# A change to a kernel

A Trainium2 kernel in raw Bass. Each change is traced through the code before it is run; then its result is given, and at the end why.

## The inputs

From the reference program:

~~~python
kernel_name = 'mk_gnn_ffn_d2_gnn_r32_84ba40'
~~~

The reference program's inputs, by name, type and shape:

~~~text
x: float32 [3125, 256]
src: int32 [50000]
dst: int32 [50000]
edge_attr_3: float32 [50000, 3]
edge_weight: float32 [50000]
L0_gnn_weight: float32 [256, 256]
L0_gnn_learnable_diag: float32 [256]
L0_gnn_bias: float32 [256]
L0_ffn_gate_w: float32 [256, 16]
L0_ffn_gate_b: float32 [16]
L0_ffn_w1: float32 [16, 256, 512]
L0_ffn_b1: float32 [16, 512]
L0_ffn_w2: float32 [16, 512, 256]
L0_ffn_b2: float32 [16, 256]
L0_ffn_gamma: float32 [256]
L0_ffn_beta: float32 [256]
L1_gnn_W: float32 [256, 256]
L1_gnn_a_src: float32 [8, 32]
L1_gnn_a_dst: float32 [8, 32]
L1_gnn_edge_W: float32 [256, 3]
L1_gnn_edge_b: float32 [256]
L1_gnn_bias: float32 [256]
L1_ffn_W1: float32 [256, 1024]
L1_ffn_b1: float32 [1024]
L1_ffn_Wg: float32 [1024, 8]
L1_ffn_bg: float32 [8]
L1_ffn_Wd: float32 [8, 1024, 256]
L1_ffn_bd: float32 [8, 256]
~~~

## The kernel

This version passes the check below. Parts that the changes do not touch are left out, as marked.

~~~python
import concourse.bass as bass
from concourse import mybir
from concourse.alu_op_type import AluOpType as ALU
from contextlib import ExitStack, contextmanager
F32 = mybir.dt.float32
I32 = mybir.dt.int32
BF16 = mybir.dt.bfloat16
ACT = mybir.ActivationFunctionType
AX = mybir.AxisListType.X
P = 128
N = 3125
C = 256
KC = C // P
NT = (N + P - 1) // P
NPAD = NT * P
E = 50000
EP, EJ = 125, 400
# ... lines 18 to 24 left out
H, D = 8, 32
E0, F0 = 16, 512
E1, F1 = 8, 1024
FC0, FC1 = F0 // P, F1 // P
S0 = (2 * NPAD + E0 * (P - 1)) // P
S1 = (NPAD + E1 * (P - 1)) // P
# ... lines 31 to 33 left out
BG = 4
# ... lines 35 to 41 left out
        self.eng, self.sem, self.base, self.n = eng, sem, 0, 0
# ... lines 43 to 46 left out
    def turn(self, i, per):
        self.start, self.per = (self.base + self.n if not hasattr(self, "start") else self.start), per
        self.base, self.n = self.start + i * per, 0
# ... lines 50 to 53 left out
class Pool_:
    def __init__(self, nc, ctx, tag):
        self.nc, self.ctx, self.tag = nc, ctx, tag
    def sb(self, name, shape, dt=F32):
        return self.ctx.enter_context(self.nc.sbuf_tensor(f"{self.tag}_{name}", shape, dt))
    def ps(self, name, shape, dt=F32):
        return self.ctx.enter_context(self.nc.psum_tensor(f"{self.tag}_{name}", shape, dt))
    def sem(self, name):
        sem = self.nc.alloc_semaphore(f"{self.tag}_{name}")
        self.ctx.callback(spent.append, sem)
        return sem
# ... lines 65 to 69 left out
def bc(ap, at, n):
    shape = list(ap.shape)
    ap = ap.unsqueeze(at)
    return ap.broadcast_to(shape[:at] + [n] + shape[at:])
# ... lines 74 to 86 left out
        def _(pool):
            nc.gpsimd.iota(cst["iota"][:], pattern=[[1, P]], base=0, channel_multiplier=0,
                           allow_small_or_imprecise_dtypes=True).then_inc(s_pool, 1)
            nc.gpsimd.iota(ip[:], pattern=[[0, 1]], base=0, channel_multiplier=1,
                           allow_small_or_imprecise_dtypes=True).then_inc(s_pool, 1)
        @block.vector
        def _(dve):
            link = Chain(dve, s_chain)
            dve.wait_ge(s_pool, 2)
            link(nc.vector.tensor_scalar(cst["lower"][:], cst["iota"][:], ip[:, 0:1], None, ALU.is_gt))
            link(nc.vector.tensor_scalar(cst["ident"][:], cst["iota"][:], ip[:, 0:1], None, ALU.is_equal))
            link(nc.vector.tensor_copy(cst["identb"][:], cst["ident"][:]))
            link(nc.vector.memset(cst["ones"][:], 1.0))
# ... lines 100 to 113 left out
    ends, base, cmp, at, start = (w[m] for m in ("ends", "base", "cmp", "at", "start"))
# ... lines 115 to 129 left out
    count, before = a.sb("count", [P, 2, K]), a.sb("before", [P, K])
    src, dst, nxt = (a.sb(m, [P, EJ], I32) for m in ("src", "dst", "nxt"))
    ew, attr, part, down = a.sb("ew", [P, EJ]), a.sb("attr", [P, EJ, 3]), a.sb("part", [P, EJ], I32), a.sb("down", [P, EJ])
# ... lines 133 to 135 left out
    wide = [a.sb(f"wide{k}", [P, 2, P]) for k in range(3)]
# ... lines 137 to 143 left out
    turned, pos_ps, row_ps = a.ps("turned", [P, 512]), a.ps("pos", [P, 512]), [a.ps(f"row{k}", [P, 512]) for k in range(2)]
    s_chain, s_count, s_sums, s_fill, s_tail, s_rec = (a.sem(m) for m in ("chain", "count", "sums", "fill", "tail", "rec"))
    s_edge, s_over, s_act, s_std, s_wide, s_row, s_seen = (
        a.sem(m) for m in ("edge", "over", "act", "std", "wide", "row", "seen"))
    s_wn, s_bias, s_turned, s_enc, s_zero, s_split, s_out = (
        a.sem(m) for m in ("wn", "bias", "turned", "enc", "zero", "split", "out"))
    s_src, s_dst, s_in, s_next, s_falls, s_fell, s_clear, s_keys, s_of, s_pos, s_none = (
        a.sem(m) for m in ("src", "dst", "in", "next", "falls", "fell", "clear", "keys", "of", "pos", "none"))
# ... lines 152 to 266 left out
                last = nc.tensor.transpose(turned[0:3, o * P:(o + 1) * P], wn[:, o, :], cst["ident"][:])
# ... lines 268 to 273 left out
                last = nc.tensor.matmul(pos_ps[:EP, 0:EJ], cst["ident"][:EP, 0:EP], seen[:EP, k, :],
                                        start=(k == 0), stop=(k == K - 1))
# ... lines 276 to 321 left out
    part, digit, pos = a.sb("part", [P, EJ], I32), a.sb("digit", [P, EJ]), a.sb("pos", [P, EJ], I32)
    before, count, total, base = (a.sb(m, [P, NT]) for m in ("before", "count", "total", "base"))
# ... lines 324 to 327 left out
    s_chain, s_count, s_sums, s_back, s_begin = (a.sem(m) for m in ("chain", "count", "sums", "back", "begin"))
# ... lines 329 to 370 left out
        def _(pe):
            with guarded(pe, only_if):
                for d, (shift, K) in enumerate(digits):
                    pe.wait_ge(s_count, d + 1)
                    nc.tensor.matmul(below_ps[:, 0:K], cst["lower"][:EP, :], count[:EP, 0:K], start=True, stop=True)
                    nc.tensor.matmul(total_ps[:, 0:K], cst["ones"][:EP, :], count[:EP, 0:K], start=True, stop=True).then_inc(s_sums, 1)
# ... lines 377 to 391 left out
        def _(sp):
            with guarded(sp, only_if):
                for d in range(len(digits)):
                    for s in range(2):
                        sp.wait_ge(s_free[s], (d + 1) * turns * 16 * B)
                    if d + 1 < len(digits):
                        sp.dma_start(rec[:EP], table[0:E].rearrange("(p j) r -> p j r", p=EP)).then_inc(s_back, 16)
                        sp.wait_ge(s_back, 16 * (d + 1))
def message_rows(nc, a, A, cst, n, tab1, starts, buckets, gbs, dump, mtab, etab, segtab, ix1, penn, wts, s_w1, s_wts,
                 x, mean, scale, agg):
    H8 = H
    RO, RL, ES, SR = 4, 7, 8, 3 * BG
    RS, late, AHEAD = RO + RL, E0 // 2, 3
# ... lines 405 to 424 left out
     s_line, s_seg, s_back, s_isend, s_cnt, s_penn, s_clear, s_lines) = (a.sem(m) for m in (
         "chain", "ix", "hot", "turned", "hott", "eth", "mm", "rw", "id", "go", "fields", "rcb", "rct", "place", "prep",
         "line", "seg", "back", "isend", "cnt", "penn", "clear", "lines"))
    s_shift, s_n, s_agg, s_here, s_sum, s_took, s_bias = (
        a.sem(m) for m in ("shift", "n", "agg", "here", "sum", "took", "bias"))
    s_rows = [a.sem(f"rows{s}") for s in range(RS)]
    s_tile, s_free = [a.sem(f"tile{s}") for s in range(8)], [a.sem(f"free{s}") for s in range(RS)]
    s_store, s_segst = [a.sem(f"store{s}") for s in range(ES)], [a.sem(f"segst{s}") for s in range(2)]
    rows = sorted1[:].rearrange("p g (q r) -> p g q r", r=8)
# ... lines 434 to 436 left out
        at = groups(t)
# ... lines 438 to 570 left out
                V.tensor_tensor(x[:, i, :], x[:, i, :], wts["bi"][:], ALU.add).then_inc(s_bias, 1)
# ... lines 572 to 750 left out
TURNS = NT // TB
HW = H * (D + 1)
HR = C + H
HN = C + H
HP = C + 2 * H
# ... lines 756 to 761 left out
    row_broadcast(sp, wts["bi"][:], A["L0_gnn_bias"], sem)
# ... lines 763 to 769 left out
class Norm:
# ... lines 771 to 777 left out
    def stats(self, link, V, i, row):
        link(V.bn_stats(self.st[:, i, :], row))
    def variance(self, link, V, c):
        at = self.of(c)
# ... lines 782 to 790 left out
        at = self.of(c)
# ... lines 792 to 794 left out
        at = self.of(c)
        dve.wait_ge(self.s_std, c + 1)
        link(V.reciprocal(self.t0[:, at], self.t0[:, at]))
    def apply(self, V, i, to, row):
        return V.tensor_scalar(to, row, self.mean[:, i:i + 1], self.t0[:, i:i + 1], ALU.subtract, ALU.mult)
def nodes0(nc, a, cst, wts, s_wts, x, n, agg, ntab, logits):
    two = range(2)
    xs, xt = [a.sb(f"xs{s}", [P, C]) for s in two], [a.sb(f"xt{s}", [P, C]) for s in two]
    nn, xg = [a.sb(f"nn{s}", [P, TB, C]) for s in two], [a.sb(f"xg{s}", [P, C]) for s in two]
    p_t, p_o, p_g = ([a.ps(f"{m}{s}", [P, 512]) for s in two] for m in ("p_t", "p_o", "p_g"))
    p_l, p_b = a.ps("p_l", [P, 512]), a.ps("p_b", [P, 512])
    norm = Norm(a, "norm")
    s_chain, s_dg, s_xs, s_t, s_xt, s_o, s_up, s_n, s_g, s_xg, s_l, s_took, s_b, s_b1 = (a.sem(m) for m in (
        "chain", "dg", "xs", "t", "xt", "o", "up", "n", "g", "xg", "l", "took", "b", "b1"))
    s_store = [a.sem(f"store{s}") for s in two]
    AHEAD, BEHIND = 2, 8
    with nc.Block() as block:
        @block.sync
        def _(sp):
            for c in range(TURNS):
                sp.wait_ge(s_n, (c + 1) * TB)
                sp.dma_start(ntab[c * TB * P:(c + 1) * TB * P].rearrange("(t p) c -> p t c", p=P),
                             nn[c % 2][:]).then_inc(s_store[c % 2], 16)
            for k in two:
                sp.wait_ge(s_store[k], 16 * ((TURNS - k + 1) // 2))
        @block.vector
        def _(dve):
# ... lines 822 to 832 left out
            def normalized(c):
                norm.scale(dve, link, V, c)
                if c >= 2:
                    dve.wait_ge(s_store[c % 2], 16 * (c // 2))
                    dve.wait_ge(s_g, (c - 1) * TB)
                for b in range(TB):
                    norm.apply(V, c * TB + b, nn[c % 2][:, b, :], x[:, c * TB + b, :]).then_inc(s_n, 1)
# ... lines 840 to 860 left out
        def _(pe):
            T = nc.tensor
            def turn(i):
                pe.wait_ge(s_xs, i + 1)
                if i >= 2:
                    pe.wait_ge(s_xt, i - 1)
                for k in range(KC):
                    last = T.transpose(p_t[i % 2][:, k * P:(k + 1) * P], xs[i % 2][:, k * P:(k + 1) * P], cst["ident"][:])
                last.then_inc(s_t, 1)
# ... lines 870 to 963 left out
            def _(act):
                act.wait_ge(s_arg, 1)
                to = top[1] if ranks == 2 else logits
                nc.scalar.activation(to[:], to[:], ACT.Exp).then_inc(s_exp, 1)
def route(nc, a, cst, keys, ranks, K, S, experts, gather_at, scatter_at, first_load=None):
    J = ranks * NT
# ... lines 970 to 972 left out
    before, count, groups, ends, base = (a.sb(m, [P, K]) for m in ("before", "count", "groups", "ends", "base"))
    ti, posf, posi, part = a.sb("ti", [P, K], I32), a.sb("posf", [P, J]), a.sb("posi", [P, J], I32), a.sb("part", [P, J], I32)
# ... lines 975 to 980 left out
    at, late = a.sb("at", [P, S]), a.sb("late", [P, S])
    below_ps, total_ps, p_code = a.ps("below", [P, 512]), a.ps("total", [P, 512]), a.ps("p_code", [P, 512])
    s_pool, s_chain, s_count, s_sums, s_hot, s_code = (a.sem(m) for m in ("pool", "chain", "count", "sums", "hot", "code"))
    with nc.Block() as block:
        @block.gpsimd
        def _(pool):
            nc.gpsimd.iota(column[:], pattern=[[1, J]], base=0, channel_multiplier=0,
                           allow_small_or_imprecise_dtypes=True).then_inc(s_pool, 1)
            nc.gpsimd.iota(spare[:], pattern=[[P, S]], base=ranks * NPAD, channel_multiplier=1,
                           allow_small_or_imprecise_dtypes=True).then_inc(s_pool, 1)
        @block.sync
        def _(sp):
            if first_load is not None:
                first_load(sp)
        @block.vector
        def _(dve):
# ... lines 997 to 1021 left out
            for i in range(PARTS):
# ... lines 1023 to 1028 left out
                V.tensor_tensor(hot[i % 2][:], bc(cst["iota"][:], 1, JP), bc(lane[:, js], 2, P), ALU.is_equal).then_inc(s_hot, 1)
# ... lines 1030 to 1043 left out
        def _(pe):
            pe.wait_ge(s_count, 1)
            nc.tensor.matmul(below_ps[:, 0:K], cst["lower"][:], count[:], start=True, stop=True)
            nc.tensor.matmul(total_ps[:, 0:K], cst["ones"][:], count[:], start=True, stop=True).then_inc(s_sums, 1)
            for i in range(PARTS):
                pe.wait_ge(s_hot, i + 1)
                for j in range(JP):
                    last = nc.tensor.matmul(p_code[:, 0:3 * S], hot[i % 2][:, j, :], code[i % 2][:, j].rearrange("p k s -> p (k s)"),
# ... lines 1052 to 1059 stand in the diff
    xt, ht = [a.sb(f"xt{s}", [P, C]) for s in two], [a.sb(f"ht{s}", [P, FC, P]) for s in two]
    turned, y = [a.ps(f"turned{s}", [P, 512]) for s in two], [a.ps(f"y{s}", [P, 512]) for s in two]
    hidden = [a.ps(f"hidden{s}", [P, HB * 512]) for s in two]
# ... lines 1063 to 1076 stand in the diff
            def gather(t):
                if t >= RS:
                    pool.wait_ge(s_turned, t - RS + 1)
                    pool.sem_inc(s_go, 1)
# ... lines 1081 to 1113 stand in the diff
            for s in slots:
                pool.wait_ge(s_out[s], 16 * ((tiles - s + RS - 1) // RS))
        @block.vector
        def _(dve):
            V = nc.vector
            def expert(t):
                return dve.value_load(experts[0:1, t:t + 1], min_val=0, max_val=count - 1)
            def first_weights(t, e):
                if t:
                    dve.wait_ge(s_hidden, t)
                V.tensor_copy(own1[:], w1[:, bass.ds(e, 1)].rearrange("p a k f -> p (a k) f")).then_inc(s_own1, 1)
                if t >= 2:
                    dve.wait_ge(s_ht, t - 1)
                V.tensor_copy(bias[t % 2][:], b1t[:, bass.ds(e, 1), :].rearrange("p a f -> p (a f)")).then_inc(s_bias, 1)
            def second_weights(t, e):
                if t:
                    dve.wait_ge(s_y, t)
                V.tensor_copy(own2[:], w2[:, bass.ds(e, 1)].rearrange("p a f c -> p (a f) c")).then_inc(s_own2, 1)
            def emit(t, e):
                dve.wait_ge(s_y, t + 1)
# ... lines 1134 to 1170 stand in the diff
            def turn(t):
                pe.wait_ge(s_rows[t % RS], 16 * (t // RS + 1))
                if t >= 2:
                    pe.wait_ge(s_xt, t - 1)
                for k in range(KC):
                    last = T.transpose(turned[t % 2][:, k * P:(k + 1) * P], rows[t % RS][:, k * P:(k + 1) * P], cst["ident"][:])
# ... lines 1177 to 1184 stand in the diff
                    for k in range(KC):
                        last = T.matmul(hidden[t % 2][:, f * P:(f + 1) * P], own1[:, k, f * P:(f + 1) * P],
                                        xt[t % 2][:, k * P:(k + 1) * P], start=(k == 0), stop=(k == KC - 1))
                last.then_inc(s_hidden, 1)
            def second_products(t):
                pe.wait_ge(s_ht, t + 1)
                pe.wait_ge(s_own2, t + 1)
                if t >= 2:
                    pe.wait_ge(s_ys, t - 1)
                for f in range(FC):
                    last = T.matmul(y[t % 2][:, 0:C], ht[t % 2][:, f, :], own2[:, f, :], start=(f == 0), stop=(f == FC - 1))
                last.then_inc(s_y, 1)
            for sem, value in ready:
# ... lines 1198 to 1208 left out
        def _(act):
            S = nc.scalar
            def copy_rows(t):
                act.wait_ge(s_turned, t + 1)
                if t >= 2:
                    act.wait_ge(s_hidden, t - 1)
# ... lines 1215 to 1222 stand in the diff
                    last = S.activation(ht[t % 2][:, f, :], hidden[t % 2][:, f * P:(f + 1) * P], func,
                                        bias=bias[t % 2][:, f:f + 1])
                last.then_inc(s_ht, 1)
            copy_rows(0)
            copy_rows(1)
            for t in range(tiles):
# ... lines 1229 to 1234 stand in the diff
    got.append([acc[:, c * TB:(c + 1) * TB, 0:C] for c in range(TURNS)])
    n2 = [a.sb(f"n2{s}", [P, TB, C]) for s in two]
    w, av, minus = a.sb("w", [P, KC, HP]), a.sb("av", [P, 2, C]), a.sb("minus", [P, P], BF16)
    tmp, none = a.sb("tmp", [P, KC, C]), a.sb("none", [P, HR])
    xt = [a.sb(f"xt{s}", [P, C]) for s in two]
    row = [a.sb(f"row{s}", [P, HP]) for s in range(4)]
    p_w = a.ps("p_w", [P, KC, C])
    p_t, p_o, p_less, p_left = ([a.ps(f"{m}{s}", [P, 512]) for s in range(k)] for m, k in (
        ("p_t", 2), ("p_o", 2), ("p_less", 2), ("p_left", 1)))
    norm, again = Norm(a, "norm"), Norm(a, "again")
# ... lines 1245 to 1248 left out
    s_got, s_out = [a.sem(f"got{c}") for c in range(TURNS)], [a.sem(f"out{s}") for s in range(4)]
    with nc.Block() as block:
        @block.sync
        def _(sp):
# ... lines 1253 to 1256 left out
            def store(i):
                sp.wait_ge(s_row, i + 1)
                sp.dma_start(hdram[i * P:(i + 1) * P], row[i % 4][:, H:HP]).then_inc(s_out[i % 4], 16)
# ... lines 1260 to 1268 left out
            for k in range(4):
                sp.wait_ge(s_out[k], 16 * ((NT - k + 3) // 4))
# ... lines 1271 to 1297 left out
            V.tensor_scalar(minus[:], cst["ident"][:], -1.0, None, ALU.mult).then_inc(s_minus, 1)
# ... lines 1299 to 1313 left out
        def _(pe):
            T = nc.tensor
            def turn(i):
                pe.wait_ge(s_n, i + 1)
                if i >= 2:
                    pe.wait_ge(s_xt, i - 1)
                for k in range(KC):
                    last = T.transpose(p_t[i % 2][:, k * P:(k + 1) * P], n2[i // TB % 2][:, i % TB, k * P:(k + 1) * P],
                                       cst["ident"][:])
                last.then_inc(s_t, 1)
# ... lines 1324 to 1363 left out
        def _(act):
            S = nc.scalar
            def apply(i):
                c, b = i // TB, i % TB
                if b == 0:
                    act.wait_ge(s_shift, c + 1)
                    if c >= 2:
                        act.wait_ge(s_t, (c - 1) * TB)
                S.activation(n2[c % 2][:, b, :], x[:, i, :], ACT.Identity, bias=again.mean[:, i:i + 1],
                             scale=again.t0[:, i:i + 1]).then_inc(s_n, 1)
            def copy_turned(i):
                act.wait_ge(s_t, i + 1)
                if i >= 2:
                    act.wait_ge(s_o, i - 1)
                S.copy(xt[i % 2][:], p_t[i % 2][:, 0:C]).then_inc(s_xt, 1)
            def take(i):
                act.wait_ge(s_o, i + 1)
                if i >= 4:
                    act.wait_ge(s_out[i % 4], 16 * (i // 4))
                    act.wait_ge(s_left, i - 3)
                S.copy(row[i % 4][:], p_o[i % 2][:, 0:HP]).then_inc(s_row, 1)
                S.copy(hparts[:, i, 0, :], p_o[i % 2][:, 0:HN]).then_inc(s_first, 1)
            def second(i):
                act.wait_ge(s_less, i + 1)
                S.copy(hparts[:, i, 1, :], p_less[i % 2][:, 0:HN]).then_inc(s_second, 1)
            def third(i):
                act.wait_ge(s_left, i + 1)
                S.copy(hparts[:, i, 2, :], p_left[0][:, 0:HN]).then_inc(s_third, 1)
            def clear(i):
                S.copy(acc[:, i, :], none[:]).then_inc(s_clear, 1)
            act.wait_ge(s_pw, 1)
            S.copy(w[:, :, H:H + C], p_w[:]).then_inc(s_w, 1)
# ... lines 1396 to 1419 left out
def ffn0(nc, cst, A, wts, s_w1, x, ntab, logits, wt):
    ytab = nc.dram_tensor("ytab0", (2 * NPAD + S0 * P, C), F32, kind="Internal").ap()
    with ExitStack() as c1:
        b = Pool_(nc, c1, "ffn0x")
        w2, b2b = b.sb("w2", [P, E0, FC0, C]), b.sb("b2b", [P, E0, C])
        experts, gather_at, scatter_at = b.sb("experts", [1, S0], I32), b.sb("gat", [P, S0], I32), b.sb("sat", [P, S0], I32)
        s_w2 = b.sem("w2")
        def load(sp):
            for e in range(E0):
                sp.dma_start(w2[:, e], A["L0_ffn_w2"][e].rearrange("(k p) c -> p k c", p=P)).then_inc(s_w2, 16)
            row_broadcast(sp, b2b[:], A["L0_ffn_b2"], s_w2)
        with ExitStack() as c2:
            keys = Pool_(nc, c2, "ffn0k").sb("keys", [P, 2 * NT])
            gate(nc, "gate0", cst, logits, E0, keys, [w[:] for w in wt])
            route(nc, Pool_(nc, c2, "route0"), cst, keys, 2, E0, S0, experts[:], gather_at[:], scatter_at[:], load)
        with ExitStack() as c2:
# ... lines 1436 to 1475 stand in the diff
        return len(tiles(c)) * P
    with nc.Block() as block:
        @block.sync
        def _(sp):
            row_broadcast(sp, bi[:], A["L1_gnn_bias"], s_bi)
            sp.dma_start(flat[:], A["L1_ffn_b1"].rearrange("(f p) -> f p", p=P)).then_inc(s_in, 16)
            sp.dma_start(w1[:], A["L1_ffn_W1"].rearrange("(k p) f -> p k f", p=P)).then_inc(s_in, 16)
            sp.dma_start(wg[:], A["L1_ffn_Wg"].rearrange("(k p) e -> p k e", p=P)).then_inc(s_in, 16)
            row_broadcast(sp, bg[:], A["L1_ffn_bg"], s_in)
# ... lines 1485 to 1521 stand in the diff
        @block.tensor
        def _(pe):
            T = nc.tensor
            def turn(i):
                pe.wait_ge(s_n, i + 1)
# ... lines 1527 to 1543 stand in the diff
                if f == 0 and c:
                    pe.wait_ge(s_flip, c)
                T.matmul(p_g[0:E1, 0:wide(c)], wg[:, f, :], ht[j % 2][:, 0:wide(c)], start=(f == 0),
                         stop=(f == FC1 - 1)).then_inc(s_g, 1)
            def back(c):
                pe.wait_ge(s_flip, c + 1)
# ... lines 1550 to 1554 left out
            T.transpose(p_l[:, 0:FC1], flat[:], cst["ident"][0:FC1, 0:FC1]).then_inc(s_b1, 1)
            for i in tiles(0):
                turn(i)
            for j in range(CTURNS * FC1):
                c, f = j // FC1, j % FC1
                hidden(j)
# ... lines 1561 to 1569 stand in the diff
        def _(act):
            S = nc.scalar
            def copy_turned(i):
                c, b = i // CT, i % CT
                act.wait_ge(s_t, i + 1)
                if c >= 2 and b == 0:
                    act.wait_ge(s_h, (c - 1) * FC1)
                S.copy(xt[c % 2][:, :, b * P:(b + 1) * P], p_t[i % 2][:, 0:C].rearrange("p (k m) -> p k m", k=KC)).then_inc(s_xt, 1)
            def units(j):
# ... lines 1579 to 1593 stand in the diff
            for i in tiles(0):
                copy_turned(i)
            for j in range(CTURNS * FC1):
                c, f = j // FC1, j % FC1
# ... lines 1598 to 1604 stand in the diff
            flips(CTURNS - 1)
def split(link, V, parts, rest, src):
    link(V.tensor_copy(parts[0], src))
    link(V.tensor_tensor(rest, src, parts[0], ALU.subtract))
    link(V.tensor_copy(parts[1], rest))
    link(V.tensor_tensor(rest, rest, parts[1], ALU.subtract))
    link(V.tensor_copy(parts[2], rest))
def attention(nc, a, cst, etab, segtab, ewz, ix1, penn, gb, keep, hparts, hdram, acc, spare):
    RS, SE, TS = 12, 10, 4
    two = range(2)
# ... lines 1615 to 1620 left out
    rows = a.sb("rows", [P, RS, G, HR])
    enc = [a.sb(f"enc{s}", [P, G, C]) for s in two]
    al = [a.sb(f"al{s}", [P, BC, H]) for s in two]
    run, back = a.sb("run", [P, P]), a.sb("back", [P, P], BF16)
# ... lines 1625 to 1630 left out
    p_h = a.ps("p_h", [P, G, C])
# ... lines 1632 to 1636 left out
    (s_z, s_enc, s_h, s_prod, s_red, s_adst, s_al, s_line, s_chain, s_rb, s_back, s_backc, s_top, s_new, s_fall, s_edge,
     s_dif, s_ex, s_msg, s_wide, s_acc, s_add, s_go, s_weight, s_kept) = (a.sem(m) for m in (
         "z", "enc", "h", "prod", "red", "adst", "al", "line", "chain", "rb", "back", "backc", "top", "new", "fall", "edge",
         "dif", "ex", "msg", "wide", "acc", "add", "go", "weight", "kept"))
    s_rows, s_hz, s_seg = ([a.sem(f"{m}{s}") for s in range(k)] for m, k in (("rows", RS), ("hz", SE), ("seg", 2)))
# ... lines 1642 to 1647 left out
    with nc.Block() as block:
# ... lines 1649 to 1662 left out
        def _(pool):
            for g in range(NUG):
                if g >= RS:
                    pool.wait_ge(s_msg, g - RS + 1)
                for q in range(G):
                    nc.gpsimd.indirect_dma_start(
                        rows[:, g % RS, q, :], None, hdram,
                        bass.IndirectOffsetOnAxis(ap=ix1[:, g, q:q + 1], axis=0)).then_inc(s_rows[g % RS], 16)
        @block.tensor
        def _(pe):
# ... lines 1673 to 1728 left out
            def sums(g):
# ... lines 1730 to 1820 left out
        def _(dve):
# ... lines 1822 to 1826 left out
            def products(g):
                t, j, e = g // BG, g % BG, enc[g % 2]
                dve.wait_ge(s_h, g + 1)
                dve.wait_ge(s_enc, g + 1)
                V.tensor_tensor(e[:], e[:], p_h[:], ALU.mult).then_inc(s_prod, 1)
                dve.wait_ge(s_prod, g + 1)
                V.tensor_reduce(al[t % 2][:, j * G:(j + 1) * G, :].rearrange("p q h -> p (q h)"),
                                e[:].rearrange("p q (h d) -> p (q h) d", h=H), AX, ALU.add).then_inc(s_red, 1)
# ... lines 1835 to 1916 left out
def build(nc, A, out):
    spent.clear()
    with ExitStack() as ctx:
        top = Pool_(nc, ctx, "top")
        cst = {n: top.sb(n, [P, P]) for n in ("iota", "lower", "ident", "ones")}
# ... lines 1922 to 1930 left out
        ntab = nc.dram_tensor("ntab", (NPAD, C), F32, kind="Internal").ap()
# ... lines 1932 to 1935 left out
        with ExitStack() as cx:
# ... lines 1937 to 1955 left out
            s_w1, s_wts = w.sem("w1"), w.sem("small")
            logits, wt = w.sb("logits", [P, NT, E0]), [w.sb(f"wt{r}", [P, NT]) for r in range(2)]
            with ExitStack() as ce:
                wts["w1"] = Pool_(nc, ce, "first").sb("w1", [P, E0, KC, F0])
# ... lines 1960 to 1974 left out
            acc = Pool_(nc, cx, "sum").sb("acc", [P, NT, HW])
            with ExitStack() as c0:
                hparts = Pool_(nc, c0, "heads").sb("parts", [P, NT, 3, HN], BF16)
                with ExitStack() as c1:
                    nodes1(nc, Pool_(nc, c1, "upd1"), cst, A, wts, s_wts, x, ntab, ytab, wt, hparts, hdram, acc)
                with ExitStack() as c1:
                    attention(nc, Pool_(nc, c1, "att"), cst, etab, segtab, ewz, ix1, penn, gb[1], buckets[1], hparts, hdram, acc,
# ... lines 1982 to 1994 stand in the diff
        'L1_ffn_W1', 'L1_ffn_b1', 'L1_ffn_Wg', 'L1_ffn_bg', 'L1_ffn_Wd', 'L1_ffn_bd']
_OUT = ((N, C), 'float32')
def kernel(**inputs):
    import numpy as np
    import concourse.bacc as bacc
# ... lines 2000 to 2010 left out
~~~

## The check

Each version is built for the chip and then run in the instruction-level simulator with its race detector on. The run must end, and the outputs must be finite and agree with the reference within bounds. A version can fail by a data race, a semaphore race, a deadlock, NaN or inf, wrong values, a read of memory that it has not written, or a refusal by the build. The simulator fills memory that was never written with NaN and refuses most reads of bytes that still belong to an earlier tile. The race detector takes semaphore waits and drains, with what follows from them, as order. Queue order serves between TensorE's matmuls and transposes, except in the row-tile case below; on another engine it does not order a compute instruction's write after an earlier compute instruction's read, whatever the distance. It also counts as data races, when nothing orders them, two engines on one PSUM bank and 32-partition quadrant, reads included; two matmuls from different row tiles of one tiling mode into one bank and quadrant; and two Pool instructions in which different Q7 cores both read or both write the same 16 partitions, the cores being counted from each operand's start partition. A wait on an engine's compute instruction covers its earlier compute instructions. Most reads of SBUF or PSUM bytes last written under another tensor's name are refused, padding included.

## Change 1, to the kernel above

~~~diff
--- before.py
+++ after.py
@@ -1052,8 +1052,8 @@
                                             start=(i == 0 and j == 0), stop=(i == PARTS - 1 and j == JP - 1))
                 last.then_inc(s_code, 1)
 def run_experts(nc, a, cst, tiles, count, experts, gather_at, scatter_at, rows_table, w1, b1t, FC, w2, b2, func, ytable,
-                ready, old=None, s_old=None, extra=None):
-    RS, XS = 3, 5
+                ready, extra):
+    RS = 3
     two, slots = range(2), range(RS)
     HB = (FC * P + 511) // 512
     rows, ys = [a.sb(f"rows{s}", [P, C]) for s in slots], [a.sb(f"ys{s}", [P, C]) for s in slots]
@@ -1063,14 +1063,9 @@
     s_turned, s_xt, s_hidden, s_ht, s_y, s_ys, s_go, s_own1, s_bias, s_own2 = (
         a.sem(m) for m in ("turned", "xt", "hidden", "ht", "y", "ys", "go", "own1", "bias", "own2"))
     s_rows, s_out = ([a.sem(f"{m}{s}") for s in slots] for m in ("rows", "out"))
-    fixed = len(w1.shape) == 3
-    own1 = w1 if fixed else a.sb("own1", [P, KC, FC * P])
-    bias = [b1t[:, 0, :]] * 2 if fixed else [a.sb(f"bias{s}", [P, FC]) for s in two]
-    own2 = a.sb("own2", [P, FC, C])
+    own1, own2 = a.sb("own1", [P, KC, FC * P]), a.sb("own2", [P, FC, C])
+    bias = [a.sb(f"bias{s}", [P, FC]) for s in two]
     s_extra = a.sem("extra")
-    if old is not None:
-        xw, part = [a.sb(f"xw{s}", [P, C + 1]) for s in range(XS)], a.sb("part", [P, C])
-        s_xw, s_part = [a.sem(f"xw{s}") for s in range(XS)], a.sem("part")
     with nc.Block() as block:
         @block.gpsimd
         def _(pool):
@@ -1081,33 +1076,16 @@
                 nc.gpsimd.indirect_dma_start(
                     rows[t % RS][:], None, rows_table,
                     bass.IndirectOffsetOnAxis(ap=gather_at[:, t:t + 1], axis=0)).then_inc(s_rows[t % RS], 16)
-            def gather_old(t):
-                if t == 0:
-                    pool.wait_ge(s_old, 16)
-                if t >= XS:
-                    pool.wait_ge(s_ys, t - XS + 1)
-                nc.gpsimd.indirect_dma_start(
-                    xw[t % XS][:], None, old,
-                    bass.IndirectOffsetOnAxis(ap=gather_at[:, t:t + 1], axis=0)).then_inc(s_xw[t % XS], 16)
             def scatter(t):
                 pool.wait_ge(s_ys, t + 1)
                 pool.sem_inc(s_go, 1)
                 to = bass.IndirectOffsetOnAxis(ap=scatter_at[:, t:t + 1], axis=0)
-                if old is None:
-                    nc.gpsimd.indirect_dma_start(ytable, to, ys[t % RS][:], None).then_inc(s_out[t % RS], 16)
-                else:
-                    nc.gpsimd.indirect_dma_start(ytable, to, ys[t % RS][:], None, bounds_check=N - 1,
-                                                 oob_is_err=False).then_inc(s_out[t % RS], 16)
+                nc.gpsimd.indirect_dma_start(ytable, to, ys[t % RS][:], None).then_inc(s_out[t % RS], 16)
             for t in range(RS):
                 gather(t)
-            if old is not None:
-                for t in range(2):
-                    gather_old(t)
             for t in range(tiles):
                 if t + RS < tiles:
                     gather(t + RS)
-                if old is not None and t + 2 < tiles:
-                    gather_old(t + 2)
                 if t:
                     scatter(t - 1)
             scatter(tiles - 1)
@@ -1134,37 +1112,24 @@
                 if t >= RS:
                     dve.wait_ge(s_out[t % RS], 16 * (t // RS))
                 bias2 = b2[:, bass.ds(e, 1), :].rearrange("p a c -> p (a c)")
-                if old is None:
-                    V.tensor_tensor(ys[t % RS][:], y[t % 2][:, 0:C], bias2, ALU.add).then_inc(s_ys, 1)
-                else:
-                    if t:
-                        dve.wait_ge(s_ys, t)
-                    V.tensor_tensor(part[:], y[t % 2][:, 0:C], bias2, ALU.add).then_inc(s_part, 1)
-                    dve.wait_ge(s_part, t + 1)
-                    dve.wait_ge(s_xw[t % XS], 16 * (t // XS + 1))
-                    V.scalar_tensor_tensor(ys[t % RS][:], part[:], xw[t % XS][:, C:C + 1], xw[t % XS][:, 0:C], ALU.mult,
-                                           ALU.add).then_inc(s_ys, 1)
+                V.tensor_tensor(ys[t % RS][:], y[t % 2][:, 0:C], bias2, ALU.add).then_inc(s_ys, 1)
             for sem, value in ready:
                 dve.wait_ge(sem, value)
             e = [expert(0), expert(1)]
-            if not fixed:
-                first_weights(0, e[0])
+            first_weights(0, e[0])
             second_weights(0, e[0])
-            if not fixed:
-                first_weights(1, e[1])
+            first_weights(1, e[1])
             for t in range(tiles):
                 if t + 2 < tiles:
                     e.append(expert(t + 2))
-                    if not fixed:
-                        first_weights(t + 2, e[2])
+                    first_weights(t + 2, e[2])
                 if t + 1 < tiles:
                     second_weights(t + 1, e[1])
                 emit(t, e.pop(0))
-                if extra is not None and t < NT:
+                if t < NT:
                     to, add = extra
                     V.tensor_tensor(to[:, t, :], to[:, t, :], add, ALU.add).then_inc(s_extra, 1)
-            if extra is not None:
-                dve.wait_ge(s_extra, NT)
+            dve.wait_ge(s_extra, NT)
         @block.tensor
         def _(pe):
             T = nc.tensor
@@ -1177,8 +1142,7 @@
                 last.then_inc(s_turned, 1)
             def first_products(t):
                 pe.wait_ge(s_xt, t + 1)
-                if not fixed:
-                    pe.wait_ge(s_own1, t + 1)
+                pe.wait_ge(s_own1, t + 1)
                 if t >= 2:
                     pe.wait_ge(s_ht, t - 1)
                 for f in range(FC):
@@ -1215,8 +1179,7 @@
                 S.copy(xt[t % 2][:], turned[t % 2][:, 0:C]).then_inc(s_xt, 1)
             def units(t):
                 act.wait_ge(s_hidden, t + 1)
-                if not fixed:
-                    act.wait_ge(s_bias, t + 1)
+                act.wait_ge(s_bias, t + 1)
                 if t >= 2:
                     act.wait_ge(s_y, t - 1)
                 for f in range(FC):
@@ -1229,6 +1192,112 @@
                 units(t)
                 if t + 2 < tiles:
                     copy_rows(t + 2)
+def last_experts(nc, a, cst, tiles, experts, gather_at, scatter_at, table, w2, b2, out, s_w2, s_old):
+    RS, YS = 6, 3
+    two = range(2)
+    half = FC1 // 2
+    rows, ys = [a.sb(f"rows{s}", [P, HT]) for s in range(RS)], [a.sb(f"ys{s}", [P, C]) for s in range(YS)]
+    ht, own2, part = [a.sb(f"ht{s}", [P, FC1, P]) for s in two], [a.sb(f"own2{s}", [P, FC1, C]) for s in two], a.sb("part", [P, C])
+    turned, y = [a.ps(f"turned{s}", [P, FC1, P]) for s in two], [a.ps(f"y{s}", [P, 512]) for s in two]
+    s_turned, s_ht, s_y, s_ys, s_go, s_own2, s_part = (a.sem(m) for m in ("turned", "ht", "y", "ys", "go", "own2", "part"))
+    s_rows, s_out = ([a.sem(f"{m}{s}") for s in range(k)] for m, k in (("rows", RS), ("out", YS)))
+    with nc.Block() as block:
+        @block.gpsimd
+        def _(pool):
+            def gather(t):
+                if t >= RS:
+                    pool.wait_ge(s_ys, t - RS + 1)
+                    pool.sem_inc(s_go, 1)
+                nc.gpsimd.indirect_dma_start(
+                    rows[t % RS][:], None, table,
+                    bass.IndirectOffsetOnAxis(ap=gather_at[:, t:t + 1], axis=0)).then_inc(s_rows[t % RS], 16)
+            def scatter(t):
+                pool.wait_ge(s_ys, t + 1)
+                pool.sem_inc(s_go, 1)
+                nc.gpsimd.indirect_dma_start(
+                    out, bass.IndirectOffsetOnAxis(ap=scatter_at[:, t:t + 1], axis=0), ys[t % YS][:], None,
+                    bounds_check=N - 1, oob_is_err=False).then_inc(s_out[t % YS], 16)
+            pool.wait_ge(s_old, 16)
+            for t in range(RS - 1):
+                gather(t)
+            for t in range(tiles):
+                if t:
+                    scatter(t - 1)
+                if t + RS - 1 < tiles:
+                    gather(t + RS - 1)
+            scatter(tiles - 1)
+            for s in range(YS):
+                pool.wait_ge(s_out[s], 16 * ((tiles - s + YS - 1) // YS))
+        @block.vector
+        def _(dve):
+            V = nc.vector
+            def expert(t):
+                return dve.value_load(experts[0:1, t:t + 1], min_val=0, max_val=E1 - 1)
+            def second_weights(t, e):
+                if t >= 2:
+                    dve.wait_ge(s_y, t - 1)
+                V.tensor_copy(own2[t % 2][:], w2[:, bass.ds(e, 1)].rearrange("p a f c -> p (a f) c")).then_inc(s_own2, 1)
+            def emit(t, e):
+                bias2 = b2[:, bass.ds(e, 1), :].rearrange("p a c -> p (a c)")
+                row = rows[t % RS]
+                dve.wait_ge(s_y, t + 1)
+                if t:
+                    dve.wait_ge(s_ys, t)
+                V.tensor_tensor(part[:], y[t % 2][:, 0:C], bias2, ALU.add).then_inc(s_part, 1)
+                dve.wait_ge(s_part, t + 1)
+                dve.wait_ge(s_rows[t % RS], 16 * (t // RS + 1))
+                if t >= YS:
+                    dve.wait_ge(s_out[t % YS], 16 * (t // YS))
+                V.scalar_tensor_tensor(ys[t % YS][:], part[:], row[:, F1 + C:F1 + C + 1], row[:, F1:F1 + C], ALU.mult,
+                                       ALU.add).then_inc(s_ys, 1)
+            dve.wait_ge(s_w2, 16 * (E1 + 1))
+            e = [expert(0), expert(1)]
+            second_weights(0, e[0])
+            second_weights(1, e[1])
+            for t in range(tiles):
+                if t + 2 < tiles:
+                    e.append(expert(t + 2))
+                emit(t, e.pop(0))
+                if t + 2 < tiles:
+                    second_weights(t + 2, e[1])
+        @block.tensor
+        def _(pe):
+            T = nc.tensor
+            def turn(t):
+                pe.wait_ge(s_rows[t % RS], 16 * (t // RS + 1))
+                if t >= 2:
+                    pe.wait_ge(s_ht, 2 * (t - 1))
+                for f in range(FC1):
+                    last = T.transpose(turned[t % 2][:, f, :], rows[t % RS][:, f * P:(f + 1) * P], cst["ident"][:])
+                    if f % half == half - 1:
+                        last.then_inc(s_turned, 1)
+            def products(t):
+                pe.wait_ge(s_own2, t + 1)
+                if t >= 2:
+                    pe.wait_ge(s_ys, t - 1)
+                for f in range(FC1):
+                    if f % half == 0:
+                        pe.wait_ge(s_ht, 2 * t + f // half + 1)
+                    last = T.matmul(y[t % 2][:, 0:C], ht[t % 2][:, f, :], own2[t % 2][:, f, :], start=(f == 0),
+                                    stop=(f == FC1 - 1))
+                last.then_inc(s_y, 1)
+            turn(0)
+            for t in range(tiles):
+                if t + 1 < tiles:
+                    turn(t + 1)
+                products(t)
+        @block.scalar
+        def _(act):
+            S = nc.scalar
+            def copy_rows(t):
+                for k in two:
+                    act.wait_ge(s_turned, 2 * t + k + 1)
+                    if t >= 2 and k == 0:
+                        act.wait_ge(s_y, t - 1)
+                    at = slice(k * half, (k + 1) * half)
+                    S.copy(ht[t % 2][:, at, :], turned[t % 2][:, at, :]).then_inc(s_ht, 1)
+            for t in range(tiles):
+                copy_rows(t)
 def nodes1(nc, a, cst, A, wts, s_wts, x, n_table, ytable, wt, hparts, hdram, acc):
     two = range(2)
     got = [[a.sb(f"got{r}{c}", [P, TB, C])[:] for c in range(TURNS)] for r in two]
@@ -1436,40 +1505,42 @@
             run_experts(nc, Pool_(nc, c2, "exp0"), cst, S0, E0, experts, gather_at, scatter_at, ntab, wts["w1"][:], wts["b1t"],
                         FC0, w2, b2b, ACT.Relu, ytab, ((s_w1, 16 * E0), (s_w2, 16 * (E0 + 1))), extra=(x, wts["be"][:]))
     return ytab
-def ffn1(nc, cst, x, ntab, out, front):
-    wt, w1, w2, b1t, b2b, logits, s_w2, old = (front[m] for m in ("wt", "w1", "w2", "b1t", "b2b", "logits", "s_w2", "old"))
+def ffn1(nc, cst, out, front):
+    wt, w2, b2b, logits, s_w2, table = (front[m] for m in ("wt", "w2", "b2b", "logits", "s_w2", "table"))
     with ExitStack() as c1:
         k = Pool_(nc, c1, "ffn1k")
         keys = k.sb("keys", [P, NT])
         experts, gather_at, scatter_at = k.sb("experts", [1, S1], I32), k.sb("gat", [P, S1], I32), k.sb("sat", [P, S1], I32)
         s_old = k.sem("old")
         def keep_weights(sp):
-            sp.dma_start(old[:, C:C + 1].rearrange("(t p) c -> p t c", p=P), wt[:].unsqueeze(2),
+            sp.dma_start(table[:, F1 + C:F1 + C + 1].rearrange("(t p) c -> p t c", p=P), wt[:].unsqueeze(2),
                          allow_slow_non_contiguous=True).then_inc(s_old, 16)
         gate(nc, "gate1", cst, logits, E1, keys, [wt[:]])
         with ExitStack() as c2:
             route(nc, Pool_(nc, c2, "route1"), cst, keys, 1, E1, S1, experts[:], gather_at[:], scatter_at[:], keep_weights)
         with ExitStack() as c2:
-            run_experts(nc, Pool_(nc, c2, "exp1"), cst, S1, E1, experts, gather_at, scatter_at, ntab, w1[:], b1t,
-                        FC1, w2, b2b, ACT.Gelu, out, ((s_w2, 16 * (E1 + 1)),), old, s_old)
+            last_experts(nc, Pool_(nc, c2, "exp1"), cst, S1, experts, gather_at, scatter_at, table, w2, b2b, out, s_w2, s_old)
+HT = F1 + C + 4
 CT = 4
 CTURNS = (NT + CT - 1) // CT
-def hidden1(nc, a, cst, A, x, acc, n, ntab, front):
-    w1, w2, b1t, b2b, logits, s_w2, old = (front[m] for m in ("w1", "w2", "b1t", "b2b", "logits", "s_w2", "old"))
+def hidden1(nc, a, cst, A, x, acc, front):
+    w2, b2b, logits, s_w2, table = (front[m] for m in ("w2", "b2b", "logits", "s_w2", "table"))
     two = range(2)
-    HS = 4
+    RS, half = 3, FC1 // 2
+    w1, b1t = a.sb("w1", [P, KC, F1]), a.sb("b1t", [P, FC1])
+    n, hr = [a.sb(f"n{s}", [P, CT, C]) for s in two], [a.sb(f"hr{s}", [P, CT, half * P]) for s in range(RS)]
     den, part = a.sb("den", [P, NT, H]), [a.sb(f"part{s}", [P, C]) for s in two]
     flat, wg, bg = a.sb("flat", [FC1, P]), a.sb("wg", [P, FC1, E1]), a.sb("bg", [P, E1])
     bi = a.sb("bi", [P, C])
     xt, ht = [a.sb(f"xt{s}", [P, KC, CT * P]) for s in two], [a.sb(f"ht{s}", [P, CT * P]) for s in two]
     flip = [a.sb(f"flip{s}", [E1, CT * P]) for s in two]
-    p_t = [a.ps(f"p_t{s}", [P, 512]) for s in two]
-    p_h = [a.ps(f"p_h{s}", [P, 512]) for s in range(HS)]
+    p_t, p_h, p_r = ([a.ps(f"{m}{s}", [P, 512]) for s in two] for m in ("p_t", "p_h", "p_r"))
     p_g, p_l = a.ps("p_g", [P, 512]), a.ps("p_l", [P, 512])
     norm = Norm(a, "norm", CT)
     s_chain, s_in, s_b1, s_bt, s_n, s_t, s_xt, s_h, s_ht, s_g, s_flip, s_l = (a.sem(m) for m in (
         "chain", "in", "b1", "bt", "n", "t", "xt", "h", "ht", "g", "flip", "l"))
-    s_store, s_bi = a.sem("store"), a.sem("bi")
+    s_store, s_bi, s_back, s_hr = (a.sem(m) for m in ("store", "bi", "back", "hr"))
+    s_kept = [a.sem(f"kept{s}") for s in range(RS)]
     def tiles(c):
         return range(c * CT, min(c * CT + CT, NT))
     def wide(c):
@@ -1485,37 +1556,68 @@
             for e in range(E1):
                 sp.dma_start(w2[:, e], A["L1_ffn_Wd"][e].rearrange("(k p) c -> p k c", p=P)).then_inc(s_w2, 16)
             row_broadcast(sp, b2b[:], A["L1_ffn_bd"], s_w2)
-            for c in range(CTURNS):
+            def store_x(c):
                 lo, hi = tiles(c)[0], tiles(c)[-1] + 1
                 sp.wait_ge(s_n, hi)
-                sp.dma_start(ntab[lo * P:hi * P].rearrange("(t p) c -> p t c", p=P), n[:, lo:hi, :]).then_inc(s_store, 16)
-                sp.dma_start(old[lo * P:hi * P, 0:C].rearrange("(t p) c -> p t c", p=P), x[:, lo:hi, :]).then_inc(s_store, 16)
-            sp.wait_ge(s_store, 32 * CTURNS)
+                sp.dma_start(table[lo * P:hi * P, F1:F1 + C].rearrange("(t p) c -> p t c", p=P),
+                             x[:, lo:hi, :]).then_inc(s_store, 16)
+            def store_units(m):
+                lo, hi, at = tiles(m // 2)[0], tiles(m // 2)[-1] + 1, m % 2 * half * P
+                sp.wait_ge(s_hr, (m + 1) * half)
+                sp.dma_start(table[lo * P:hi * P, at:at + half * P].rearrange("(t p) f -> p t f", p=P),
+                             hr[m % RS][:, 0:hi - lo, :]).then_inc(s_kept[m % RS], 16)
+            store_x(0)
+            store_x(1)
+            for c in range(CTURNS):
+                store_units(2 * c)
+                store_units(2 * c + 1)
+                if c + 2 < CTURNS:
+                    store_x(c + 2)
+            sp.wait_ge(s_store, 16 * CTURNS)
+            for k in range(RS):
+                sp.wait_ge(s_kept[k], 16 * ((2 * CTURNS - k + RS - 1) // RS))
         @block.vector
         def _(dve):
             link, V = Chain(dve, s_chain), nc.vector
             sums = acc[:].rearrange("p t (h d) -> p t h d", d=D + 1)
-            def nodes(c):
-                for i in tiles(c):
-                    to = part[i % 2]
-                    link(V.tensor_tensor(to[:].rearrange("p (h d) -> p h d", d=D), sums[:, i, :, 0:D],
-                                         bc(den[:, i, :], 2, D), ALU.mult))
-                    link(V.tensor_tensor(to[:], to[:], bi[:], ALU.add))
-                    link(V.tensor_tensor(x[:, i, :], x[:, i, :], to[:], ALU.add))
-                    norm.stats(link, V, i, x[:, i, :])
-                norm.variance(link, V, c)
+            def node(i):
+                to = part[i % 2]
+                link(V.tensor_tensor(to[:].rearrange("p (h d) -> p h d", d=D), sums[:, i, :, 0:D],
+                                     bc(den[:, i, :], 2, D), ALU.mult))
+                link(V.tensor_tensor(to[:], to[:], bi[:], ALU.add))
+                link(V.tensor_tensor(x[:, i, :], x[:, i, :], to[:], ALU.add))
+                norm.stats(link, V, i, x[:, i, :])
             def normalized(c):
                 norm.scale(dve, link, V, c)
-                for i in tiles(c):
-                    norm.apply(V, i, n[:, i, :], x[:, i, :]).then_inc(s_n, 1)
+                if c >= 2:
+                    dve.wait_ge(s_t, tiles(c - 2)[-1] + 1)
+                for b, i in enumerate(tiles(c)):
+                    norm.apply(V, i, n[c % 2][:, b, :], x[:, i, :]).then_inc(s_n, 1)
+            def units_back(j):
+                c, m, f = j // FC1, j // half, j % half
+                dve.wait_ge(s_back, j + 1)
+                if f == 0 and m >= RS:
+                    dve.wait_ge(s_kept[m % RS], 16 * (m // RS))
+                V.tensor_copy(hr[m % RS][:, 0:len(tiles(c)), f * P:(f + 1) * P],
+                              p_r[j % 2][:, 0:wide(c)].rearrange("p (t m) -> p t m", m=P)).then_inc(s_hr, 1)
             link(V.tensor_scalar(den[:], sums[:, :, :, D], 1e-10, None, ALU.max))
             link(V.reciprocal(den[:], den[:]))
             dve.wait_ge(s_bi, 16)
-            nodes(0)
-            for c in range(CTURNS):
-                if c + 1 < CTURNS:
-                    nodes(c + 1)
+            for c in two:
+                for i in tiles(c):
+                    node(i)
+                norm.variance(link, V, c)
                 normalized(c)
+            for j in range(CTURNS * FC1):
+                c, f = j // FC1, j % FC1
+                units_back(j)
+                if c + 2 < CTURNS:
+                    if f < len(tiles(c + 2)):
+                        node(tiles(c + 2)[f])
+                    if f == CT:
+                        norm.variance(link, V, c + 2)
+                    if f == CT + 2:
+                        normalized(c + 2)
             dve.wait_ge(s_in, 64)
             dve.wait_ge(s_l, CTURNS)
             link(V.tensor_tensor(logits[:], p_l[:, 0:NT * E1].rearrange("p (t e) -> p t e", e=E1), bc(bg[:], 1, NT), ALU.add))
@@ -1527,17 +1629,26 @@
                 if i >= 2:
                     pe.wait_ge(s_xt, i - 1)
                 for k in range(KC):
-                    last = T.transpose(p_t[i % 2][:, k * P:(k + 1) * P], n[:, i, k * P:(k + 1) * P], cst["ident"][:])
+                    last = T.transpose(p_t[i % 2][:, k * P:(k + 1) * P], n[i // CT % 2][:, i % CT, k * P:(k + 1) * P],
+                                       cst["ident"][:])
                 last.then_inc(s_t, 1)
             def hidden(j):
                 c, f = j // FC1, j % FC1
                 pe.wait_ge(s_xt, tiles(c)[-1] + 1)
-                if j >= HS:
-                    pe.wait_ge(s_ht, j - HS + 1)
+                if j >= 2:
+                    pe.wait_ge(s_ht, j - 1)
                 for k in range(KC):
-                    last = T.matmul(p_h[j % HS][:, 0:wide(c)], w1[:, k, f * P:(f + 1) * P], xt[c % 2][:, k, 0:wide(c)],
+                    last = T.matmul(p_h[j % 2][:, 0:wide(c)], w1[:, k, f * P:(f + 1) * P], xt[c % 2][:, k, 0:wide(c)],
                                     start=(k == 0), stop=(k == KC - 1))
                 last.then_inc(s_h, 1)
+            def turn_units(j):
+                c = j // FC1
+                pe.wait_ge(s_ht, j + 1)
+                if j >= 2:
+                    pe.wait_ge(s_hr, j - 1)
+                for b in range(len(tiles(c))):
+                    last = T.transpose(p_r[j % 2][:, b * P:(b + 1) * P], ht[j % 2][:, b * P:(b + 1) * P], cst["ident"][:])
+                last.then_inc(s_back, 1)
             def gates(j):
                 c, f = j // FC1, j % FC1
                 pe.wait_ge(s_ht, j + 1)
@@ -1561,9 +1672,11 @@
                 if c + 1 < CTURNS and f >= 3 and f - 3 < len(tiles(c + 1)):
                     turn(tiles(c + 1)[f - 3])
                 if j:
+                    turn_units(j - 1)
                     gates(j - 1)
                 if c and f == 2:
                     back(c - 1)
+            turn_units(CTURNS * FC1 - 1)
             gates(CTURNS * FC1 - 1)
             back(CTURNS - 1)
         @block.scalar
@@ -1579,15 +1692,16 @@
                 c, f = j // FC1, j % FC1
                 act.wait_ge(s_h, j + 1)
                 if j >= 2:
+                    act.wait_ge(s_back, j - 1)
                     act.wait_ge(s_g, j - 1)
-                S.activation(ht[j % 2][:, 0:wide(c)], p_h[j % HS][:, 0:wide(c)], ACT.Gelu, bias=b1t[:, 0, f:f + 1]).then_inc(s_ht, 1)
+                S.activation(ht[j % 2][:, 0:wide(c)], p_h[j % 2][:, 0:wide(c)], ACT.Gelu, bias=b1t[:, f:f + 1]).then_inc(s_ht, 1)
             def flips(c):
                 act.wait_ge(s_g, (c + 1) * FC1)
                 if c >= 2:
                     act.wait_ge(s_l, c - 1)
                 S.copy(flip[c % 2][:, 0:wide(c)], p_g[0:E1, 0:wide(c)]).then_inc(s_flip, 1)
             act.wait_ge(s_b1, 1)
-            S.copy(b1t[:, 0, :], p_l[:, 0:FC1]).then_inc(s_bt, 1)
+            S.copy(b1t[:], p_l[:, 0:FC1]).then_inc(s_bt, 1)
             act.wait_ge(s_bt, 1)
             norm.root(act, S, 0)
             norm.root(act, S, 1)
@@ -1598,7 +1712,7 @@
                 units(j)
                 if c and f == 0:
                     flips(c - 1)
-                if f == 1 and c + 2 < CTURNS:
+                if f == CT + 2 and c + 2 < CTURNS:
                     norm.root(act, S, c + 2)
                 if c + 1 < CTURNS and f >= 3 and f - 3 < len(tiles(c + 1)):
                     copy_turned(tiles(c + 1)[f - 3])
@@ -1982,13 +2096,12 @@
                               [wts["wn"][:].rearrange("p k c -> p (k c)"), wts["gabe"][:].rearrange("p r c -> p (r c)")])
             reuse_semaphores(nc)
             f = Pool_(nc, cx, "ffn1")
-            front = dict(wt=f.sb("wt", [P, NT]), w1=f.sb("w1", [P, KC, F1]), w2=f.sb("w2", [P, E1, FC1, C]),
-                         b1t=f.sb("b1t", [P, 1, FC1]), b2b=f.sb("b2b", [P, E1, C]), logits=f.sb("logits", [P, NT, E1]),
-                         s_w2=f.sem("w2"), old=nc.dram_tensor("xwtab", (NPAD, C + 1), F32, kind="Internal").ap())
+            front = dict(wt=f.sb("wt", [P, NT]), w2=f.sb("w2", [P, E1, FC1, C]), b2b=f.sb("b2b", [P, E1, C]),
+                         logits=f.sb("logits", [P, NT, E1]), s_w2=f.sem("w2"),
+                         table=nc.dram_tensor("htab", (NPAD, HT), F32, kind="Internal").ap())
             with ExitStack() as c0:
-                n = Pool_(nc, c0, "nodes1").sb("n", [P, NT, C])
-                hidden1(nc, Pool_(nc, c0, "hid1"), cst, A, x, acc, n, ntab, front)
-            ffn1(nc, cst, x, ntab, out, front)
+                hidden1(nc, Pool_(nc, c0, "hid1"), cst, A, x, acc, front)
+            ffn1(nc, cst, out, front)
 _INS = ['x', 'src', 'dst', 'edge_attr_3', 'edge_weight', 'L0_gnn_weight', 'L0_gnn_learnable_diag', 'L0_gnn_bias',
         'L0_ffn_gate_w', 'L0_ffn_gate_b', 'L0_ffn_w1', 'L0_ffn_b1', 'L0_ffn_w2', 'L0_ffn_b2', 'L0_ffn_gamma',
         'L0_ffn_beta', 'L1_gnn_W', 'L1_gnn_a_src', 'L1_gnn_a_dst', 'L1_gnn_edge_W', 'L1_gnn_edge_b', 'L1_gnn_bias',
~~~

### Trace

1. The diff, hunk by hunk.
- `run_experts` signature, buffers, Pool, DVE, PE and ACT hunks: the `old` and `fixed` branches go, with `xw`, `part`, `s_xw`, `s_part`.
- New `last_experts`: SBUF `rows`×6, `ys`×3, `ht`×2, `own2`×2, `part`; PSUM `turned`×2, `y`×2.
- `ffn1`: weights go to column 1280 of `table`; `HT = F1 + C + 4` = 1284.
- `hidden1` allocations: local `w1`, `b1t`, `n`×2, `hr`×3; PSUM `p_t`, `p_h`, `p_r` ×2; `s_back`, `s_hr`, `s_kept`.
- SP: `store_x`, `store_units`.
- DVE: `node`, `normalized`, `units_back`, a new loop.
- PE: `n` indexing, `p_h[j % 2]`, `turn_units`.
- ACT: a wait on `s_back`, 2-D `b1t`, `norm.root` moved to `f == CT + 2`.
- `build`: `htab` of shape (3200, 1284).

2. Constants: NT = 25, FC1 = 8, half = 4, CT = 4, CTURNS = 7 (chunk 6 holds tile 24 only), j runs 0..55, m runs 0..13, S1 = (3200 + 1016)//128 = 32.

3. `run_experts`: the `ffn0` call had `old=None`, passes `extra=`, and has a four-dimensional `w1`, so `fixed` was false. The removed waits (`s_old`, `s_xw`, `s_part`, `s_ys` in `emit` and in `gather_old`) belonged to the `old` path only.

4. PSUM. `hidden1`: 2 + 2 + 2 + `p_g` + `p_l` = 8 banks. `last_experts`: `turned` is 4096 B, two banks each, plus two `y`: 6 banks. Each half of `turned` is one 2 KiB bank. ACT reads half 0 after `s_turned >= 2t+1` while PE writes half 1, the other bank. `turn(t)` waits for `s_ht >= 2(t-1)`, which is both copies of t-2.

5. SBUF. In `hidden1`, `n` shrinks from 25600 B to 8192 B and `hr` adds 24576 B: growth 7168 B. `last_experts` takes 30816 + 3072 + 8192 + 16384 + 1024 = 59488 B, while `w1` is gone from `front`. The resident total cannot be formed from the printed lines.

6. Can the new `hidden1` order deadlock? DVE first runs chunks 0 and 1; `normalized(0)` waits `s_std >= 1`. ACT reaches `norm.root(act, S, 0)` after `s_b1` and `s_bt`, which need no DVE work. The body of `root` is left out.
- In the loop, DVE `units_back(j)` needs PE `turn_units(j)`, issued in PE trip j+1 after `hidden(j+1)`.
- j=4: `units_back(4)`, then `variance(2)`. `units_back(4)` needs PE trip 5: `hidden(5)` (`s_ht >= 4`), `turn(6)` (`s_xt >= 5`, ACT trip 3), `turn_units(4)` (`s_ht >= 5`, `s_hr >= 3`). All come before ACT's `root(2)` in trip 6, so `variance(2)` is reached.
- j=6: `units_back(6)` needs PE trip 7: `hidden(7)` (`s_ht >= 6`), `turn_units(6)` (`s_ht >= 7`). `units(6)` precedes `root(2)`. `copy_turned(7)` follows `root(2)` and is needed by `hidden(8)` only.
- `normalized(2)` waits `s_t >= 4` and `s_std >= 3`; both are met. PE first needs `s_n >= 9` in trip 11.
- c=4: `tiles(6)` has one tile, `node(24)` at f=0, `variance(6)` at f=4, `normalized(6)` at f=6; `turn(24)` at j=43 needs `s_n >= 25`, reached at j=38.
No cycle appears in these trips.

7. SP order. `store_units(m)` waits `s_hr >= 4(m+1)`; `units_back` at f=0, m≥3 waits `s_kept[m%3] >= 16*(m//3)`. For m=3 (j=12), `store_units(0)` was issued after `s_hr >= 4`. For m=5 (j=20), `store_units(2)` stands behind `store_x(2)`, which needs `s_n >= 12`, given at j=6. Final counts: slots 0, 1, 2 receive 5, 5, 4 stores; (14-k+2)//3 = 5, 5, 4. One DMA is in flight per `s_kept` semaphore, and `s_store` is waited only at its total 112.

8. Reuse in `hidden1`. `n[c%2]` is rewritten after `s_t >= tiles(c-2)[-1]+1`, the last transpose of chunk c-2. `p_r[j%2]` is rewritten after `s_hr >= j-1`. `ht[j%2]` is rewritten after `s_back >= j-1` and `s_g >= j-1`. `p_h[j%2]` is rewritten after `s_ht >= j-1`. `x[:, lo:hi]` is stored after `s_n >= hi`, which covers the earlier `node` writes. In chunk 6, `p_r[:, 0:128]` and `hr[:, 0:1]` are written and read at the same width. `units_back` reads PSUM between `node` and `norm` instructions on other bytes.

9. Layout. `p_h` is [unit, node]; `turn_units` gives [node, unit] per tile; `hr[:, t, f*P:]` goes to table columns `m%2*512 + f*128`, which is unit chunk j%8. `last_experts.turn` transposes back to [unit, node] as `lhsT`, matching `own2[:, f, :]`.

10. `last_experts` ordering.
- `gather(t)`, t≥6, waits `s_ys >= t-5`: `emit(t-6)` is done, and through `s_y` and `s_ht` so is `turn(t-6)`. In trip t, `scatter(t-1)` already waited `s_ys >= t`.
- DVE order: w0, w1, emit 0, w2, emit 1, w3. After `pop`, `e[1]` is expert t+2. `second_weights(t+2)` waits `s_y >= t+1`, the last reader of `own2[t%2]`. `s_own2 >= t+1` names weights t.
- `part`: written after `s_ys >= t`, read after `s_part >= t+1`.
- `ys[t%3]`: `s_out >= 16*(t//3)`; `scatter(t-3)` needs only `s_ys >= t-2`. Final counts 11, 11, 10 agree with (32-s+2)//3.
- `products(t)` waits `s_ys >= t-1` for `y[t%2]`; `copy_rows(t)` waits `s_y >= t-1` for `ht[t%2]`.
- PE order turn 0, turn 1, products 0, turn 2: `copy_rows(2)` needs `s_y >= 1`, issued before `turn(2)`.
- `scalar_tensor_tensor` has SBUF inputs and scalar all starting at partition 0.
Each reuse has its wait.

11. Who writes `htab` before the gather reads it? `store_units` writes columns 0..1023, `store_x` columns 1024..1279, `keep_weights` column 1280, all for 3200 rows. Columns 1281..1283 have no writer. `gather` copies `table` whole into `rows[t % RS][:]` of width 1284, so from `gather(0)` on it reads 12 unwritten bytes per row. The earlier `xwtab` had C + 1 columns, every one written, so this read is new.

12. Where do those bytes go? `turn` reads `rows[:, 0:1024]`; `emit` reads `row[:, F1 + C:F1 + C + 1]` and `row[:, F1:F1 + C]`. No engine instruction touches columns 1281..1283, so the NaN fill reaches no arithmetic and no output. The bytes of `rows` are written by the gather under their own name. The check lists a read of unwritten memory as a failure, yet also describes such memory as NaN-filled; the stated refusal concerns bytes last written under another tensor's name, and `htab` is a fresh DRAM tensor. Whether a DMA that only carries NaN-filled DRAM bytes is stopped, the Trainium skill does not say.

13. Weighing. No race, semaphore miscount or cycle was found in steps 3 to 10. One defect is present on every schedule: each gather reads three never-written columns of `htab` and moves NaN into `rows`. It is met at `gather(0)` of `last_experts`, and it matches the listed failure of reading memory that was not written. Below it ranks SBUF room, which could not be summed. If the copy is tolerated, the version passes, since `emit` and `turn` stop at column 1280. The forecast is that the gather's read of the unwritten padding stops the run.

Verdict before the run: it reads memory that it has not written, or goes out of bounds (chance of passing: 42 in 100).

### Result

The version produced NaN or inf.

~~~text
NonfiniteError: htab has 384 nan elements, 0.23364485981308408% of the runs that the gather moves
~~~

## Trying a fix

Step 11 found it: columns 1281..1283 of `htab` have no writer. One gather moves 128 rows, so 128 × 3 = 384 elements, and 384 / (128 × 1284) is the 0.2336%. `HT` sizes both `htab` and `rows`; dropping the padding there leaves only written columns.

~~~diff
--- before.py
+++ after.py
@@ -1521,5 +1521,5 @@
         with ExitStack() as c2:
             last_experts(nc, Pool_(nc, c2, "exp1"), cst, S1, experts, gather_at, scatter_at, table, w2, b2b, out, s_w2, s_old)
-HT = F1 + C + 4
+HT = F1 + C + 1
 CT = 4
 CTURNS = (NT + CT - 1) // CT
~~~

With `HT` = 1281 every column has a writer: `store_units` 0..1023, `store_x` 1024..1279, `keep_weights` 1280. The last column read, F1 + C, still lies inside the row. Each `rows` tile shrinks from 5136 to 5124 bytes, so no room is lost, and no wait count changes. The row pitch is no longer a multiple of 16 bytes but keeps 4-byte alignment. The remaining risk is a fault later in `last_experts`, where steps 9 and 10 found none. Chance of passing: 90 in 100.

The patched version passed the check.

The run confirms that the three unwritten columns were the fault and that the narrower row builds and ends with finite, agreeing outputs; the patched version was not run on a chip. The patch cures the fault: the gather no longer moves unwritten bytes. It adds no wait and gives up only the padding, with its 16-byte row pitch. Another place to mend was SP, with a store that fills those columns.

## Why change 1 failed

The rule that decides the case comes from the message: NaN among the elements that a gather moves stops the run, whether or not an instruction uses them later. What counts is the whole row that the gather moves, not the part of it that `turn` and `emit` read.

Before the change, `gather_old` was protected by the shape of its table: `xwtab` had `C + 1` columns, all written.

By the code only the checker objects: `turn` and `emit` read no column past 1280, so on a chip the stale bytes would reach no output (not run).

The trace in hindsight. Step 11 decided it. The result settles step 12's doubt: the simulator stops a gather that merely carries NaN-filled DRAM elements, and it reports them as non-finite values rather than as the read of unwritten memory that step 13 and the verdict named.

Step 6 is false in "needed by `hidden(8)` only": `hidden(9)` to `hidden(15)` and `turn(9)` also wait for `s_xt >= 8`. `hidden(8)` is the first of them, so no cycle follows.

Step 6 rested on the left-out body of `root`, and step 5 could not form the SBUF total. The patched version builds and passes, which settles space and ordering for the check. No second fault showed.

To carry over. When a change packs several fields into one internal DRAM table that a gather reads by whole rows, check that the column ranges of all writers together cover the whole row, for every row that the gather may name. Unwritten padding columns that the gather moves stop the simulator even when no engine reads them.
